# A change to a kernel

A Trainium2 kernel in raw Bass. Each change is traced through the code before it is run; then its result is given, and at the end why.

## The inputs

The reference program's inputs, by name, type and shape:

~~~text
L0_attn_x: float32 [4, 512, 128]
L0_attn_ln_g: float32 [128]
L0_attn_ln_b: float32 [128]
L0_attn_mh_g: float32 [8, 64]
L0_attn_mh_b: float32 [8, 64]
L0_attn_W_up_l: float32 [256, 128]
L0_attn_b_up_l: float32 [256]
L0_attn_W_up_r: float32 [512, 128]
L0_attn_b_up_r: float32 [512]
L0_attn_W_down: float32 [128, 512]
L0_attn_b_down: float32 [128]
L0_attn_conv_w: float32 [4]
L0_attn_conv_b: float32 []
L0_attn_W_skip: float32 [512, 256]
L0_attn_b_skip: float32 [512]
L0_attn_W_i: float32 [8, 256]
L0_attn_b_i: float32 [8]
L0_attn_W_f: float32 [8, 256]
L0_attn_b_f: float32 [8]
L0_attn_W_o: float32 [512, 256]
L0_attn_b_o: float32 [512]
L0_attn_W_q: float32 [512, 256]
L0_attn_b_q: float32 [512]
L0_attn_W_k: float32 [512, 256]
L0_attn_b_k: float32 [512]
L0_attn_W_v: float32 [512, 256]
L0_attn_b_v: float32 [512]
L0_ffn_w_router: float32 [128, 8]
L0_ffn_w1: float32 [8, 128, 512]
L0_ffn_b1: float32 [8, 512]
L0_ffn_w2: float32 [8, 512, 128]
L0_ffn_b2: float32 [8, 128]
~~~

## The kernel

This version passes the check below. Parts that the changes do not touch are left out, as marked.

~~~python
# ... lines 1 to 3 stand in the diff
F32 = mybir.dt.float32
F32R = mybir.dt.float32r
BF16 = mybir.dt.bfloat16
I32 = mybir.dt.int32
U32 = mybir.dt.uint32
ALU = mybir.AluOpType
ACT = mybir.ActivationFunctionType
AX_X = mybir.AxisListType.X
P = 128
D = 128
NT = 16
NB = 4
NC = 4
S = NC * P
NE = 8
F = 512
# ... lines 20 to 24 left out
H = 8
HD = 64
HID = H * HD
NP_ = H // 2
CAP = 15.0
# ... lines 30 to 42 stand in the diff
ROW = {"mhb": 0, "mhg": 512, "bdown": 1024, "cw": 1152, "cb": 1156}
NBROW, NROW = 2048, 1157
class Steps:
    def __init__(self, eng, sem):
        self.eng, self.sem, self.base, self.n = eng, sem, 0, 0
    def did(self, ins):
        ins.then_inc(self.sem, 1)
        self.n += 1
    def do(self, ins):
        self.did(ins)
        self.eng.wait_ge(self.sem, self.base + self.n)
    def settle(self):
        self.eng.wait_ge(self.sem, self.base + self.n)
    def loop(self, i, per):
        self.before = self.base + self.n
        self.base, self.n, self.per = self.before + i * per, 0, per
    def looped(self, count):
        assert self.n == self.per, (self.n, self.per)
        self.base, self.n = self.before + count * self.per, 0
def macaron(nc, x, consts, colpack, rowpack, w_router, w1, w2, b2, wul, wult, wurt, wqt, wkt, wskt, wvt, wot,
# ... lines 63 to 67 left out
    with ExitStack() as ctx:
        def sb(name, shape, dt=F32):
            return ctx.enter_context(nc.sbuf_tensor(name, shape, dt))
        def sem(name):
            return ctx.enter_context(nc.semaphore(name))
        bank = [ctx.enter_context(nc.psum_tensor(f"bank{i}", [P, 512], F32)) for i in range(8)]
        with ExitStack() as first:
            def whole(name, shape):
                return first.enter_context(nc.sbuf_tensor(name, shape, F32))
            W2 = whole("W2", [P, NE, FC, D])
# ... lines 78 to 84 stand in the diff
            XN1 = second.enter_context(nc.sbuf_tensor("XN1", [P, NT, SLOT], F32))
        WQH, WKH, WSKH = (sb(name, [P, 2, HID], F32R) for name in ("WQH", "WKH", "WSKH"))
        XCH = sb("XCH", [P, 2, 512], F32R)
# ... lines 88 to 97 stand in the diff
        B2 = sb("B2", [P, NE, D])
# ... lines 99 to 105 stand in the diff
        HBX = sb("HBX", [P, 2])
# ... lines 107 to 110 left out
        BIAS3 = sb("BIAS3", [65, 4 * HID], BF16)
# ... lines 112 to 118 stand in the diff
        def row(name, w):
# ... lines 120 to 122 left out
        def col(name, i=0, lo=0, hi=P):
            return COLS[lo:hi, COL[name] + i:COL[name] + i + 1]
        ident = const("ident")
# ... lines 126 to 155 left out
        SA = sb("SA", [P, 4, 6])
# ... lines 157 to 176 stand in the diff
        KW = sb("KW", [P, 2, H, HD])
        VX = sb("VX", [P, 2, H, HD + 1])
# ... lines 179 to 187 stand in the diff
        w1r_flat = W1R[:, :, :].rearrange("p i n -> p (i n)")
        H2 = w1r_flat[:, 0:HID].rearrange("p (h d) -> p h d", h=H)
# ... lines 190 to 196 left out
        CREDIT = sb("CREDIT", [1, 10])
        x_loaded = [sem(f"x_loaded_{q}") for q in range(4)]
# ... lines 199 to 204 stand in the diff
        def per_ffn(name):
            return [sem(f"{name}_{f}") for f in range(2)]
        def per_ffn_ring(name, n=RING):
            return [[sem(f"{name}_{f}_{i}") for i in range(n)] for f in range(2)]
# ... lines 209 to 221 left out
        xt_low, xc_high, xc_low = sem("xt_low"), sem("xc_high"), sem("xc_low")
        a_var, a_rstd, z_ready, u_ready = sem("a_var"), sem("a_rstd"), sem("z_ready"), sem("u_ready")
        a_var2, a_rstd2, ubd_ready = sem("a_var2"), sem("a_rstd2"), sem("ubd_ready")
        pj_full, pj_free = sem("pj_full"), [sem(f"pj_free_{i}") for i in range(2)]
        tr_full, tr_free = sem("tr_full"), sem("tr_free")
        tanh_ready, xc_ready, rows_ready = sem("tanh_ready"), sem("xc_ready"), sem("rows_ready")
        rth_ready, m3_ready = sem("rth_ready"), sem("m3_ready")
        dm_full, dm_free, st_full, pt_ready = sem("dm_full"), sem("dm_free"), sem("st_full"), sem("pt_ready")
        hv_full, hv_read, cs_ready, qs_ready = sem("hv_full"), sem("hv_read"), sem("cs_ready"), sem("qs_ready")
        cen_ready, sq_ready, hvar_ready = sem("cen_ready"), sem("sq_ready"), sem("hvar_ready")
        hn_ready, outg_ready = sem("hn_ready"), sem("outg_ready")
        PJ = bank[0:2]
# ... lines 234 to 240 stand in the diff
        NTR = len(TR_USES)
        def pj_bank(use):
            return PJ_USES.index(use) % 2
        def pj_full_at(b, use):
# ... lines 245 to 251 stand in the diff
        def dm_read_at(b, use):
            return dm_free, b * NDM + DM_USES.index(use) + 2
# ... lines 254 to 270 left out
        @block.sync
# ... lines 272 to 278 stand in the diff
            sp.wait_ge(fill_made, 1)
            sp.dma_start(slots[0].rearrange("(k p) w -> p k w", p=P), FILL).then_inc(slots_filled[0], 16)
            sp.dma_start(W1[:, :, :], w1).then_inc(ffn_loaded, 16)
            sp.dma_start(W2[:, :, :, :], w2).then_inc(ffn_loaded, 16)
# ... lines 283 to 311 left out
            for g in range(4):
                sp.wait_ge(ffn_done[1], 4 * g + 4)
                sp.dma_start(out_v[:, 4 * g:4 * g + 4, :], X[:, 4 * g:4 * g + 4, :]).then_inc(out_stored, 16)
            sp.wait_ge(out_stored, 64)
        @block.gpsimd
        def _(pool):
# ... lines 318 to 323 stand in the diff
                lo, hi = GROUPS[f][group]
# ... lines 325 to 327 left out
                step.do(g.tensor_copy(XN[f][:, :, D], const("token")))
            def ffn(f):
                if f == 0:
                    rstd(0, 0)
                rstd(f, 1)
# ... lines 333 to 339 stand in the diff
                pool.wait_ge(slots_filled[f], 16)
# ... lines 341 to 392 left out
        def _(act):
# ... lines 394 to 403 left out
            def ffn(f):
# ... lines 405 to 407 left out
                a.activation(EX[:, :, :], EX[:, :, :], ACT.Exp).then_inc(exp_ready[f], 1)
                if f == 0:
# ... lines 410 to 416 stand in the diff
                def x_block(k, j):
                    act.wait_ge(xbt_full[f], k + 1)
                    a.activation(XBT[:, j % 2, :], bank[j % 2][:, 0:P], ACT.Copy).then_inc(xbt_copied[f], 1)
                def relu(k, j):
                    act.wait_ge(h_full[f], 2 * k + 1)
                    for c in range(2):
                        ins = a.activation(HT[:, j % 2, c, :], bank[2 + j % 2][:, c * P:(c + 1) * P], ACT.Relu,
                                           bias=W1R[:, j % 2, F + c:F + c + 1])
# ... lines 425 to 439 left out
            def head_silu(b):
# ... lines 441 to 448 left out
                a.activation(TH, YH, ACT.Tanh).then_inc(tanh_ready, 1)
            def round_xc(b):
                act.wait_ge(xc_ready, b + 2)
                a.activation(XCH[:, :, :], XC[:, :, :], ACT.Copy).then_inc(xc_high, 1)
# ... lines 453 to 461 stand in the diff
                i = pj_bank(use)
# ... lines 463 to 472 stand in the diff
            def take(b, c, what):
                act.wait_ge(*pj_full_at(b, f"{what}{c}"))
# ... lines 475 to 484 left out
            def decays(b, c, hf):
                n = b * NC + c
                act.wait_ge(pt_ready, 2 * n + 1)
                act.wait_ge(*dm_full_at(b, f"{('even', 'odd')[hf]}{c}"))
                for m in range(4):
                    h = 2 * m + hf
                    ins = a.activation(DT[:, hf, m, :], DM[:, m * P:(m + 1) * P], ACT.Exp, bias=AC[:, c, h:h + 1])
                ins.then_inc(dm_free, 1)
# ... lines 493 to 502 left out
            def out_t(b, c):
                act.wait_ge(*tr_full_at(b, f"o{c}"))
# ... lines 505 to 511 stand in the diff
                    xn_channels(1, 0)
# ... lines 513 to 518 left out
                    xn_channels(1, 1)
# ... lines 520 to 533 stand in the diff
                    head_silu(b + 1)
            def sequence(b, last):
# ... lines 536 to 544 left out
                if not last:
# ... lines 546 to 554 stand in the diff
                for high, weights in ((WVH, WVF), (WOH, WOF), (WURH, WURT)):
                    a.activation(high[:, :], weights[:, :], ACT.Copy).then_inc(w_high, 1)
                for high, weights in ((WQH, WQT), (WKH, WKT), (WSKH, WSKT)):
                    a.activation(high[:, :, :], weights[:, :, :], ACT.Copy).then_inc(w_high, 1)
# ... lines 559 to 562 left out
# ... lines 563 to 574 stand in the diff
            ffn(1)
        @block.tensor
        def _(pe):
            t_ = nc.tensor
            def mm(o, l, r, start=True, stop=True):
                return t_.matmul(o, l, r, start=start, stop=stop, skip_group_check=True)
            def mm3(o, l, r, start=True, stop=True):
                mm(o, l[0], r[0], start, False)
                mm(o, l[0], r[1], False, False)
                return mm(o, l[1], r[0], False, stop)
# ... lines 585 to 600 left out
            def ffn(f):
# ... lines 602 to 612 left out
                if f == 0:
                    pe.wait_ge(attn_loaded, 160)
                    pe.wait_ge(folds_ready, 1)
                    for i, w in enumerate((WVT, WOT)):
                        for j in range(2):
                            ins = mm(bank[4 + 2 * i][:, :], WUL[:, j, :], w[:, j, :], j == 0, j == 1)
                        ins.then_inc(fold_full, 1)
# ... lines 620 to 625 stand in the diff
# ... lines 626 to 662 left out
            def dm_wait(b, use):
                pe.wait_ge(dm_free, b * NDM + DM_USES.index(use) + 1)
                return DM
# ... lines 666 to 674 left out
            def head_x(b):
                pe.wait_ge(xt_low, b + 1)
                for j in range(2):
                    at = slice(j * P, (j + 1) * P)
# ... lines 679 to 691 stand in the diff
                    dst = pj_wait(b, f"{name}{m}")
                    for j in range(2):
                        at = slice(m * P, (m + 1) * P)
                        ins = mm3(dst[:, :], (high[:, j, at], low[:, j, at]), (XCH[:, j, :], XCL[:, j, :]),
                                  j == 0, j == 1)
                    ins.then_inc(pj_full, 1)
# ... lines 698 to 709 stand in the diff
                    ins = t_.transpose(dst[:, m * P:(m + 1) * P], KT[:, m, c * P:(c + 1) * P], ident)
                ins.then_inc(tr_full, 1)
            def project(b, c, what):
                at = slice(c * P, (c + 1) * P)
                i = "vors".index(what)
                if what == "s":
                    parts = [((XCH[:, j, at], XCL[:, j, at]), (WSKH[:, j, :], WSKL[:, j, :])) for j in range(2)]
                else:
                    high, low = {"v": (WVH, WVL), "o": (WOH, WOL), "r": (WURH, WURL)}[what]
                    parts = [((XTH[:, at], XTL[:, at]), (high[:, :], low[:, :]))]
                dst = pj_wait(b, f"{what}{c}")
                mm(dst[:, :], ONES3[:, :], BIAS3[:, i * HID:(i + 1) * HID], True, False)
                for x_, w_ in parts:
                    ins = mm3(dst[:, :], x_, w_, False, x_ is parts[-1][0])
                ins.then_inc(pj_full, 1)
            def decays(b, c, hf):
                dm_wait(b, f"{('even', 'odd')[hf]}{c}")
# ... lines 727 to 740 stand in the diff
                    pe.wait_ge(*pj_read_at(b, "k2"))
                    pe.wait_ge(*pj_read_at(b, "k3"))
                for m in range(4):
                    for hf in range(2):
                        rows = slice(hf * HD, (hf + 1) * HD)
                        ins = mm(SB[hf][:, m * P:(m + 1) * P], KT[rows, m, c * P:(c + 1) * P],
                                 QT[rows, m, c * P:(c + 1) * P])
                        if m == 3:
                            ins.then_inc(st_full, 1)
# ... lines 750 to 783 left out
            def down_out(b, c):
                dst = tr_wait(b, f"d{c}")
                for m in range(4):
                    ins = mm(dst[:, 0:D], OUTT[:, m, :], WDT[:, m, :], m == 0, m == 3)
                ins.then_inc(tr_full, 1)
# ... lines 789 to 799 stand in the diff
# ... lines 800 to 806 left out
                if nxt:
                    project(*nxt, "o")
                if last and c == 3:
# ... lines 810 to 815 stand in the diff
                if nxt:
                    project(*nxt, "r")
# ... lines 818 to 825 left out
                if last and c == 3:
                    for q in range(3):
# ... lines 828 to 833 stand in the diff
                if last:
                    for c in (2, 3):
# ... lines 836 to 860 stand in the diff
            ffn(1)
        @block.vector
        def _(dve):
            v = nc.vector
            step = Steps(dve, dve_step)
            do, did = step.do, step.did
            def bc(ap, shape):
                return ap.unsqueeze(len(ap.shape)).to_broadcast(shape)
# ... lines 869 to 897 left out
            def ffn(f):
# ... lines 899 to 901 left out
# ... lines 902 to 907 stand in the diff
                logits = bank[3][:, 0:NT * NE].rearrange("p (t e) -> p t e", e=NE)
                do(v.tensor_reduce(RT[:, 0, :], logits, AX_X, ALU.max))
                do(v.tensor_tensor(OH[:, :, :], logits, bc(RT[:, 0, :], [P, NT, NE]), ALU.is_equal))
                rev = const("rev").unsqueeze(1).to_broadcast([P, NT, NE])
# ... lines 912 to 919 left out
                do(v.tensor_tensor_scan(INCL[:, :, :].rearrange("p e t -> p (e t)"), const("reset16"),
                                        TOTE[:, :, :].rearrange("p e t -> p (e t)"), 0.0, ALU.mult, ALU.add))
# ... lines 922 to 925 left out
                do(v.tensor_tensor_scan(EB[:, 1, :], const("ones")[:, 0:NE], EB[:, 0, :], 0.0, ALU.mult, ALU.add))
# ... lines 927 to 936 left out
                do(v.tensor_tensor(BE[:, :, :], bc(const("blk"), [P, 24, NE]),
                                   EB[:, 1, :].unsqueeze(1).to_broadcast([P, 24, NE]), ALU.is_ge))
# ... lines 939 to 986 left out
                if f == 0:
# ... lines 988 to 991 left out
# ... lines 992 to 997 stand in the diff
                for j in range(2):
                    ins = v.tensor_copy(BULB[:, j, :], col("bul", j).to_broadcast([P, P]))
# ... lines 1000 to 1011 left out
                did(v.tensor_scalar(WKT[:, :, :], WKT[:, :, :], HD ** -0.5, None, ALU.mult))
# ... lines 1013 to 1019 stand in the diff
                    did(v.tensor_tensor(row(name, HID), bank[5 + 2 * i][:, :], row(name, HID), ALU.add))
# ... lines 1021 to 1025 left out
                did(v.tensor_copy(BIAS3[32:33, :], BMID))
# ... lines 1027 to 1036 stand in the diff
                step.settle()
                v.memset(MIN[:, :], 0.0).then_inc(attn_consts, 1)
# ... lines 1039 to 1061 left out
            def low_weights():
# ... lines 1063 to 1069 left out
                v.memset(CREDIT[:, 0:1], 0.0).then_inc(w_low, 1)
            def low_xt(b):
                dve.wait_ge(*pj_read_at(b, "z"))
# ... lines 1073 to 1078 stand in the diff
                v.scalar_tensor_tensor(out=XC[:, :, :], in0=TH, scalar=1.0, in1=YH,
                                       op0=ALU.add, op1=ALU.mult).then_inc(xc_ready, 1)
# ... lines 1081 to 1116 stand in the diff
                dve.wait_ge(*tr_full_at(b, f"k{c}"))
                v.tensor_tensor(KW[:, c % 2, :, :], TR[:, :].rearrange("p (h d) -> p h d", h=H),
                                bc(EW[:, c, :], [P, H, HD]), ALU.mult).then_inc(tr_free, 1)
# ... lines 1120 to 1124 left out
            def weigh(b, c, hf):
                n = b * NC + c
                dve.wait_ge(st_full, 2 * n + hf + 1)
                dve.wait_ge(*dm_read_at(b, f"{('even', 'odd')[hf]}{c}"))
                v.tensor_tensor(PT[:, hf, :, :].rearrange("p m t -> p (m t)"), SB[hf][:, :],
                                DT[:, hf, :, :].rearrange("p m t -> p (m t)"), ALU.mult).then_inc(pt_ready, 1)
# ... lines 1131 to 1164 left out
            def variance(b, c):
                dve.wait_ge(sq_ready, b * NC + c + 1)
                do(v.tensor_reduce(HS[:, 1, :], SQ[:, :, :], AX_X, ALU.add))
                v.tensor_scalar(HS[:, 2, :], HS[:, 1, :], 1.0 / HD, 1e-6, ALU.mult, ALU.add).then_inc(hvar_ready, 1)
# ... lines 1169 to 1175 left out
            def update_x(b, c):
                dve.wait_ge(*tr_full_at(b, f"d{c}"))
                t = X[:, bass.ds(b * 4 + c, 1), :].rearrange("p a d -> p (a d)")
# ... lines 1179 to 1186 stand in the diff
                if c:
# ... lines 1188 to 1191 left out
                    second_norm(b + 1)
# ... lines 1193 to 1200 stand in the diff
# ... lines 1201 to 1216 left out
            def sequence(b, last):
                for c in range(NC):
# ... lines 1219 to 1243 stand in the diff
            step.looped(NB - 1)
# ... lines 1245 to 1250 left out
        at, w = CONST[name]
# ... lines 1252 to 1256 left out
    put("mask", np.tile(np.where(p <= c, 0.0, NEG), (1, 4)))
# ... lines 1258 to 1261 left out
    put("rev", np.tile(NE - np.arange(NE), (P, 1)))
    put("thr", np.tile(P * np.arange(NT), (P, 1)))
    put("fill", NT * P + P * np.arange(NBLK)[None, :] + p)
    put("token", P * np.arange(NT)[None, :] + p)
    put("blk", np.tile(np.arange(24), (P, 1)))
    put("reset", np.tile(np.arange(S) % P != 0, (P, 1)))
    put("reset16", np.tile(np.arange(NE * NT) % NT != 0, (P, 1)))
# ... lines 1269 to 1277 left out
    cols = np.zeros((P, NCOL), np.float32)
# ... lines 1279 to 1289 left out
    gates = np.zeros((P, 2, 40), np.float32)
# ... lines 1291 to 1309 left out
~~~

## The check

Each version is built for the chip and then run in the instruction-level simulator with its race detector on. The run must end, and the outputs must be finite and agree with the reference within bounds. A version can fail by a data race, a semaphore race, a deadlock, NaN or inf, wrong values, a read of memory that it has not written, or a refusal by the build. The simulator fills memory that was never written with NaN and refuses most reads of bytes that still belong to an earlier tile.

## Change 1, to the kernel above

~~~diff
--- before.py
+++ after.py
@@ -1,3 +1,4 @@
+import math
 from contextlib import ExitStack
 import concourse.bass as bass
 from concourse import mybir
@@ -30,13 +31,14 @@
 NEG = -1.0e30
 CONST = {}
 _at = 0
-for _n, _w in (("ident", 128), ("tri", 128), ("ones", 128), ("mask", 512), ("sel", 1024), ("decl", 128),
-               ("decr", 4), ("fill", 23), ("token", 16), ("rev", 8), ("thr", 16), ("blk", 24),
-               ("reset", 512), ("reset16", 128)):
+for _n, _w in (("ident", 128), ("tri", 128), ("ones", 128), ("mask", 512), ("fill", 23), ("token", 16), ("rev", 8),
+               ("thr", 16), ("blk", 24), ("reset16", 128), ("sel", 1024), ("decl", 128), ("decr", 4), ("reset", 512)):
     CONST[_n] = (_at, _w)
     _at += _w
 NCONST = _at
-FIRST = CONST["mask"][0]
+FIRST, KEPT = CONST["mask"][0], CONST["sel"][0]
+Q = P // NC
+COPIES = Q // 8
 COL = {"g": 0, "b": 1, "bshift": 2, "bul": 10, "bq": 12, "bk": 16, "bif": 20}
 NCOL = 21
 BROW = {"bv": 0, "bo": 512, "br": 1024, "bsk": 1536}
@@ -78,7 +80,7 @@
             BROWS = whole("BROWS", [P, 4 * HID])
             WQT, WKT, WSKT = (whole(name, [P, 2, HID]) for name in ("WQT", "WKT", "WSKT"))
             WVF, WOF, WURT = (whole(name, [P, HID]) for name in ("WVF", "WOF", "WURT"))
-            WCT, WIFT = whole("WCT", [P, 256]), whole("WIFT", [P, 2, 40])
+            WCT = whole("WCT", [P, 256])
             XT, XC = whole("XT", [P, 512]), whole("XC", [P, 2, 512])
         with ExitStack() as second:
             second.enter_context(nc.sbuf_tensor("BEFORE_XN1", [P, NE * FC * D + 4 * HID], F32))
@@ -88,10 +90,10 @@
         WVH, WOH, WURH, XTH = (sb(name, [P, HID], F32R) for name in ("WVH", "WOH", "WURH", "XTH"))
         WQL, WKL, WSKL = (sb(name, [P, 2, HID], F32R) for name in ("WQL", "WKL", "WSKL"))
         WVL, WOL, WURL = (sb(name, [P, HID], F32R) for name in ("WVL", "WOL", "WURL"))
-        WCL, WIFL = sb("WCL", [P, 256], F32R), sb("WIFL", [P, 2, 40], F32R)
+        WCL = sb("WCL", [P, 256], F32R)
         XTL, XCL = sb("XTL", [P, 512], F32R), sb("XCL", [P, 2, 512], F32R)
         X = sb("X", [P, NT, D])
-        K = sb("K", [P, NCONST])
+        K = sb("K", [P, KEPT])
         COLS = sb("COLS", [P, NCOL])
         ROWS = sb("ROWS", [P, NROW])
         W1 = sb("W1", [P, NE, W1C])
@@ -99,7 +101,8 @@
         WR = sb("WR", [P, NE])
         WUL = sb("WUL", [P, 2, D])
         WULT = sb("WULT", [P, 3 + 256])
-        WCH, WIFH = sb("WCH", [P, 256], F32R), sb("WIFH", [P, 2, 40], F32R)
+        WCH = sb("WCH", [P, 256], F32R)
+        WIFT, WIF4 = sb("WIFT", [P, 2, 40]), sb("WIF4", [P, 2, 2, Q])
         WVT = sb("WVT", [P, 2, HID])
         WOT = sb("WOT", [P, 2, HID])
         WDT = sb("WDT", [P, FC, D])
@@ -112,7 +115,7 @@
         SK23 = sb("SK23", [P, 2, HID])
         BMID = SK23[0:1, :, :].rearrange("p i n -> p (i n)").bitcast(BF16)
         ONES3 = sb("ONES3", [65, P], BF16)
-        SEL3 = sb("SEL3", [72, H * P], BF16)
+        SELQ = sb("SELQ", [P, NC, H * P], BF16)
         def const(name):
             a, w = CONST[name]
             return K[:, a:a + w]
@@ -157,20 +160,26 @@
         LA = sb("LA", [P, 12, 4])
         YH = XNT[:, 0:2, :]
         TH = XNT[:, 2:4, :]
-        TIF = sb("TIF", [40, 512])
-        F15 = sb("F15", [H, 512])
-        FS = sb("FS", [H, 512])
-        GT = sb("GT", [96, 512])
-        MM = sb("MM", [H, 512])
-        MMID = sb("MMID", [H, 512], BF16)
-        M3 = sb("M3", [72, 512], BF16)
-        MIN = sb("MIN", [H, NC + 1])
-        G3 = sb("G3", [H, NC])
-        G3M = sb("G3M", [H, NC, NP_])
+        TIF = sb("TIF", [P, 2, P])
+        F15 = sb("F15", [P, P])
+        FL = sb("FL", [P, 2, P])
+        AG = sb("AG", [P, 2, P])
+        MM = sb("MM", [P, P])
+        REST = sb("REST", [P, P])
+        MHI, MMID = sb("MHI", [P, P], BF16), sb("MMID", [P, P], BF16)
+        M3 = sb("M3", [P, P], BF16)
+        ENDS, CARRY = sb("ENDS", [P, 2, NC]), sb("CARRY", [P, 2, NC])
+        MIN, MINC = sb("MIN", [P, NC + 1]), sb("MINC", [P, NC])
+        PAIR = sb("PAIR", [P, 2])
+        GM = sb("GM", [P, 2, NC * NP_])
+        IO = sb("IO", [P, 192])
+        WHERE = sb("WHERE", [P, 16])
+        SELR, DECLQ, HEADS = (sb(name, [P, P]) for name in ("SELR", "DECLQ", "HEADS"))
+        CMASK, ROWM, PICK = sb("CMASK", [P, NC]), sb("ROWM", [P, NC * NP_]), sb("PICK", [P, NC, H])
+        NMU, BIF = sb("NMU", [P, 2]), sb("BIF", [P, 2])
         AC = sb("AC", [P, NC, H])
         EW = sb("EW", [P, NC, H])
         DEC = sb("DEC", [P, NC, NP_])
-        MINM = sb("MINM", [H, NC, NP_])
         MINB = sb("MINB", [P, NC, NP_])
         E1 = sb("E1", [P, NP_, P])
         QS = sb("QS", [P, NP_, P])
@@ -179,9 +188,8 @@
         RTH = sb("RTH", [P, HID])
         xn_flat = XN0[:, :, :].rearrange("p t w -> p (t w)")
         OT = xn_flat[:, 0:2 * HID].rearrange("p (i n) -> p i n", i=2)
-        sel_at = CONST["sel"][0]
-        GR = [xn_flat[:, 2 * HID:3 * HID], xn_flat[:, 3 * HID:4 * HID],
-              K[:, sel_at:sel_at + HID], K[:, sel_at + HID:sel_at + 2 * HID]]
+        GR23 = sb("GR23", [P, 2, HID])
+        GR = [xn_flat[:, 2 * HID:3 * HID], xn_flat[:, 3 * HID:4 * HID], GR23[:, 0, :], GR23[:, 1, :]]
         SK = [HT[:, i, :, :].rearrange("p c t -> p (c t)") for i in range(2)] + [SK23[:, i, :] for i in range(2)]
         DT = WVT[:, :, :].rearrange("p i (m t) -> p i m t", t=P)
         PT = WOT[:, :, :].rearrange("p i (m t) -> p i m t", t=P)
@@ -199,6 +207,8 @@
         first_loaded, consts_loaded, cols_loaded = sem("first_loaded"), sem("consts_loaded"), sem("cols_loaded")
         ffn_loaded, attn_loaded = sem("ffn_loaded"), sem("attn_loaded")
         cleared, constants_cast = sem("cleared"), sem("constants_cast")
+        counted, picks_ready = sem("counted"), sem("picks_ready")
+        bif_scaled, bif_full, carry_ready = sem("bif_scaled"), sem("bif_full"), sem("carry_ready")
         fill_made, out_stored = sem("fill_made"), sem("out_stored")
         slots_filled = [sem(f"slots_filled_{f}") for f in range(2)]
         dve_step, pool_step = sem("dve_step"), sem("pool_step")
@@ -234,7 +244,7 @@
         TR, DM = bank[2], bank[3]
         SB = bank[4:6]
         NB_ = bank[6:8]
-        PJ_USES = ["z", "x0", "x1", "v0", "o0", "r0", "gates", "q0", "q1", "q2", "q3", "k0", "k1", "k2", "k3", "s0",
+        PJ_USES = ["z", "x0", "x1", "v0", "o0", "gates", "r0", "q0", "q1", "q2", "q3", "k0", "k1", "k2", "k3", "s0",
                    *(f"{what}{c}" for c in range(1, NC) for what in "vors")]
         NPJ = len(PJ_USES)
         TR_USES = ["k0", "k1", "u0", "k2", "u1", "o0", "d0", "k3", "u2", "o1", "d1", "o2", "d2", "o3", "d3"]
@@ -245,7 +255,7 @@
             return pj_full, b * NPJ + PJ_USES.index(use) + 1
         def pj_read_at(b, use):
             return pj_free[pj_bank(use)], b * (NPJ // 2) + PJ_USES.index(use) // 2 + 2
-        DM_USES = ["columns", *(f"{what}{c}" for c in range(NC) for what in ("even", "odd", "state"))]
+        DM_USES = ["carry", "columns", *(f"{what}{c}" for c in range(NC) for what in ("even", "odd", "state"))]
         NDM = len(DM_USES)
         def dm_full_at(b, use):
             return dm_full, b * NDM + DM_USES.index(use) + 1
@@ -272,7 +282,7 @@
         def _(sp):
             for q in range(4):
                 sp.dma_start(X[:, 4 * q:4 * q + 4, :], x_v[:, 4 * q:4 * q + 4, :]).then_inc(x_loaded[q], 16)
-            sp.dma_start(K[:, FIRST:], consts[:, FIRST:]).then_inc(consts_loaded, 16)
+            sp.dma_start(K[:, FIRST:], consts[:, FIRST:KEPT]).then_inc(consts_loaded, 16)
             sp.dma_start(COLS[:, :], colpack).then_inc(cols_loaded, 16)
             sp.dma_start(BROWS[:, :], rowpack[0:NBROW].partition_broadcast(P)).then_inc(cols_loaded, 16)
             sp.dma_start(ROWS[:, :], rowpack[NBROW:NBROW + NROW].partition_broadcast(P)).then_inc(cols_loaded, 16)
@@ -318,6 +328,17 @@
             g = nc.gpsimd
             step = Steps(pool, pool_step)
             step.did(g.memset(MHALF[:, :], -0.5))
+            def count(at, pattern, base, per_partition):
+                n = math.prod(num for _, num in pattern)
+                return g.iota(IO[:, at:at + n], pattern, base=base, channel_multiplier=per_partition,
+                              allow_small_or_imprecise_dtypes=True)
+            step.did(count(0, [[0, 1]], 0, 1))
+            step.did(count(1, [[-Q, 3]], -Q, 1))
+            step.did(count(4, [[8, 3]], 8, 0))
+            step.did(count(8, [[2, 4]], 0, 0))
+            step.did(count(16, [[0, 4], [1, Q]], 0, 0))
+            step.settle()
+            count(144, [[1, NC], [0, H]], 0, 0).then_inc(counted, 1)
             step.did(g.memset(FILL, 0.0))
             step.settle()
             def rstd(f, group):
@@ -333,7 +354,7 @@
                 if f == 0:
                     pool.wait_ge(consts_loaded, 16)
                     g.tensor_copy(FILL[:, :, D], const("fill")).then_inc(fill_made, 1)
-                    for buffer, value in ((ONES3[:, :], 1.0), (M3[:, :], 0.0), (GT[:, :], 0.0), (VX[:, :, :, :], 1.0)):
+                    for buffer, value in ((ONES3[:, :], 1.0), (VX[:, :, :, :], 1.0)):
                         g.memset(buffer, value)
                     g.memset(BIAS3[:, :].bitcast(U32), 0).then_inc(cleared, 1)
                 token_numbers(f)
@@ -410,7 +431,10 @@
                     act.wait_ge(consts_loaded, 16)
                     a.activation(IDB[:, :], ident, ACT.Copy)
                     a.activation(MASKB[:, :], const("mask"), ACT.Copy)
-                    a.activation(SEL3[:, :], const("sel")[0:72, :], ACT.Copy).then_inc(constants_cast, 1)
+                    act.wait_ge(picks_ready, 1)
+                    a.activation(SELQ[:, :, :].rearrange("p c (h s) -> p (c h) s", h=H),
+                                 PICK[:, :, :].rearrange("p c h -> p (c h)").unsqueeze(2).to_broadcast([P, NC * H, P]),
+                                 ACT.Copy).then_inc(constants_cast, 1)
                     for i, dst in enumerate((WVF, WOF)):
                         act.wait_ge(fold_full, 2 * i + 1)
                         a.activation(dst[:, :], bank[4 + 2 * i][:, :], ACT.Copy).then_inc(fold_copied, 1)
@@ -453,9 +477,9 @@
             def head_gates(b):
                 act.wait_ge(*pj_full_at(b, "gates"))
                 i = pj_bank("gates")
-                a.activation(TIF[0:H, :], PJ[i][0:H, :], ACT.Tanh, scale=1.0 / CAP, bias=col("bif", 0, 0, H))
-                a.activation(TIF[32:32 + H, :], PJ[i][32:32 + H, :], ACT.Tanh, scale=1.0 / CAP,
-                             bias=col("bif", 0, 32, 32 + H)).then_inc(pj_free[i], 1)
+                a.activation(TIF[:, 1, :], PJ[i][:, P:2 * P], ACT.Tanh, scale=1.0 / CAP, bias=BIF[:, 1:2])
+                a.activation(TIF[:, 0, :], PJ[i][:, 0:P], ACT.Tanh, scale=1.0 / CAP, bias=BIF[:, 0:1])\
+                 .then_inc(pj_free[i], 1)
             def head_qk(b, m):
                 use = f"q{m}" if m < 4 else f"k{m - 4}"
                 act.wait_ge(*pj_full_at(b, use))
@@ -463,10 +487,10 @@
                 a.activation(QKT[:, m, :], PJ[i][:, :], ACT.Identity, bias=col("bq", m)).then_inc(pj_free[i], 1)
             def head_columns(b):
                 act.wait_ge(*dm_full_at(b, "columns"))
-                cols = DM[:, 0:NC * 96].rearrange("p (c r) -> p c r", c=NC)
-                per_chunk = DM[:, 384:384 + 2 * NC * NP_].rearrange("p (i c m) -> p i c m", i=2, c=NC)
-                a.activation(AC[:, :, :], cols[:, :, 0:H], ACT.Copy)
-                a.activation(EW[:, :, :], cols[:, :, 64:64 + H], ACT.Exp)
+                cols = DM[:, 0:2 * P].rearrange("p (i c r) -> p i c r", i=2, c=NC)
+                per_chunk = DM[:, 2 * P:2 * P + 2 * NC * NP_].rearrange("p (i c m) -> p i c m", i=2, c=NC)
+                a.activation(AC[:, :, :], cols[:, 0, :, 0:H], ACT.Copy)
+                a.activation(EW[:, :, :], cols[:, 1, :, 0:H], ACT.Exp)
                 a.activation(MINB[:, :, :], per_chunk[:, 1], ACT.Copy)
                 a.activation(DEC[:, :, :], per_chunk[:, 0], ACT.Exp).then_inc(dm_free, 1)
                 act.wait_ge(*dm_read_at(b, "columns"))
@@ -505,7 +529,8 @@
                 a.activation(OUTT[:, :, :].rearrange("p m t -> p (m t)"), TR[:, :], ACT.Copy).then_inc(tr_free, 1)
             def chunk(b, c, last):
                 nxt = (b, c + 1) if c < NC - 1 else None if last else (b + 1, 0)
-                decays(b, c, 0)
+                if c:
+                    decays(b, c, 0)
                 if c >= 2:
                     out_t(b, c - 2)
                 if last and c == 3:
@@ -520,14 +545,14 @@
                 if nxt:
                     take(*nxt, "o")
                 state_decays(b, c)
+                if c == NC - 1 and not last:
+                    round_xc(b + 1)
+                    head_gates(b + 1)
                 if nxt:
                     take(*nxt, "r")
                 if c < NC - 1:
                     take(*nxt, "s")
-                elif not last:
-                    round_xc(b + 1)
-                    head_gates(b + 1)
-                else:
+                elif last:
                     xn_channels(1, 2)
                 if c == 2 and not last:
                     head_in(b + 1)
@@ -546,9 +571,9 @@
                     for m in range(4, 8):
                         head_qk(b + 1, m)
                     take(b + 1, 0, "s")
+                    head_columns(b + 1)
+                    decays(b + 1, 0, 0)
                 out_t(b, 3)
-                if not last:
-                    head_columns(b + 1)
             def split_weights():
                 act.wait_ge(y_full[0], NBLK)
                 act.wait_ge(attn_consts, 1)
@@ -563,12 +588,13 @@
             take(0, 0, "v")
             take(0, 0, "o")
             round_xc(0)
+            head_gates(0)
             take(0, 0, "r")
-            head_gates(0)
             for m in range(8):
                 head_qk(0, m)
             take(0, 0, "s")
             head_columns(0)
+            decays(0, 0, 0)
             with act.Fori(0, NB - 1) as b:
                 sequence(b, False)
             sequence(NB - 1, True)
@@ -620,6 +646,10 @@
                         for j in range(2):
                             ins = mm(bank[5 + 2 * i][:, :], BULB[:, j, :], w[:, j, :], j == 0, j == 1)
                         ins.then_inc(fold_full, 1)
+                    pe.wait_ge(bif_scaled, 1)
+                    for i in range(2):
+                        ins = mm(bank[3 - i][:, 2 * P:2 * P + 1], HEADS[32 * i:32 * i + H, :], col("bif", 0, 32 * i, 32 * i + H))
+                    ins.then_inc(bif_full, 1)
                     pe.wait_ge(fold_copied, 2)
                     pe.wait_ge(attn_consts, 1)
                 pe.wait_ge(ffn_loaded, 48)
@@ -679,13 +709,21 @@
                     mm3(pj_wait(b, f"x{j}")[:, :], (WCH[:, at], WCL[:, at]), (XTH[:, :], XTL[:, :]))\
                         .then_inc(pj_full, 1)
             def head_gates(b):
-                pe.wait_ge(xc_low, b + 1)
+                pe.wait_ge(xc_ready, b + 2)
                 dst = pj_wait(b, "gates")
-                for j in range(2):
-                    ins = mm3(dst[0:40, :], (WIFH[:, j, :], WIFL[:, j, :]), (XCH[:, j, :], XCL[:, j, :]),
-                              j == 0, j == 1)
+                for w in (1, 0):
+                    for j in range(2):
+                        for c in range(NC):
+                            ins = mm(dst[c * Q:(c + 1) * Q, w * P:(w + 1) * P], WIF4[:, j, w, :],
+                                     XC[:, j, c * P:(c + 1) * P], j == 0, j == 1)
                 ins.then_inc(pj_full, 1)
+            def head_carry(b):
+                pe.wait_ge(carry_ready, b + 1)
+                mm(dm_wait(b, "carry")[:, 0:2 * NC], SELR[:, :], ENDS[:, :, :].rearrange("p i c -> p (i c)"))\
+                    .then_inc(dm_full, 1)
             def head_qk(b, high, low, name, between=None):
+                if name == "q":
+                    pe.wait_ge(xc_low, b + 1)
                 for m in range(4):
                     if m == 1 and between:
                         between()
@@ -698,12 +736,10 @@
             def head_columns(b):
                 pe.wait_ge(rows_ready, b + 1)
                 dst = dm_wait(b, "columns")
-                for c in range(NC):
-                    t_.transpose(dst[:, c * 96:(c + 1) * 96], GT[:, c * P:(c + 1) * P], ident[0:96, 0:96])
-                for i, per_chunk in enumerate((G3M, MINM)):
-                    ins = mm(dst[:, 384 + i * NC * NP_:384 + (i + 1) * NC * NP_], const("decl")[0:H, :],
-                             per_chunk[:, :, :].rearrange("p c m -> p (c m)"))
-                ins.then_inc(dm_full, 1)
+                for i in range(2):
+                    t_.transpose(dst[:, i * P:(i + 1) * P], AG[:, i, :], ident)
+                mm(dst[:, 2 * P:2 * P + 2 * NC * NP_], DECLQ[:, :], GM[:, :, :].rearrange("p i n -> p (i n)"))\
+                    .then_inc(dm_full, 1)
             def k_tokens(b, c):
                 dst = tr_wait(b, f"k{c}")
                 for m in range(4):
@@ -727,14 +763,12 @@
                 mm(DM[:, :], IDB[:, :], MASKB[:, :], True, False)
                 for m in range(4):
                     h = 2 * m + hf
-                    ins = mm(DM[:, m * P:(m + 1) * P], SEL3[:, h * P:(h + 1) * P], M3[:, c * P:(c + 1) * P],
-                             False, m == 3)
+                    ins = mm(DM[:, m * P:(m + 1) * P], SELQ[:, c, h * P:(h + 1) * P], M3[:, :], False, m == 3)
                 ins.then_inc(dm_full, 1)
             def state_decays(b, c):
                 dm_wait(b, f"state{c}")
                 for m in range(4):
-                    ins = mm(DM[:, m * P:(m + 1) * P], SEL3[:, 2 * m * P + HD:2 * m * P + HD + P],
-                             M3[:, c * P:(c + 1) * P])
+                    ins = mm(DM[:, m * P:(m + 1) * P], SELQ[:, c, 2 * m * P + HD:2 * m * P + HD + P], M3[:, :])
                 ins.then_inc(dm_full, 1)
             def scores(b, c):
                 if c == 0:
@@ -789,11 +823,10 @@
             def chunk(b, c, last):
                 more = c < NC - 1
                 nxt = (b, c + 1) if more else None if last else (b + 1, 0)
-                if c == 0:
-                    pe.wait_ge(m3_ready, b + 1)
-                decays(b, c, 0)
-                scores(b, c)
-                if c == 0:
+                if c:
+                    decays(b, c, 0)
+                    scores(b, c)
+                else:
                     k_tokens(b, 0)
                 if c >= 2:
                     transpose_out(b, c - 2)
@@ -810,6 +843,8 @@
                     xn_channels(1, 1)
                 if more:
                     k_tokens(b, c + 1)
+                elif not last:
+                    head_gates(b + 1)
                 state_decays(b, c)
                 if last and c == 3:
                     xn_channels(1, 2)
@@ -828,6 +863,11 @@
                         logits(1, q)
                 if c == 2 and not last:
                     head_x(b + 1)
+            def open_sequence(b):
+                head_columns(b)
+                pe.wait_ge(m3_ready, b + 1)
+                decays(b, 0, 0)
+                scores(b, 0)
             def sequence(b, last):
                 for c in range(NC):
                     chunk(b, c, last)
@@ -836,25 +876,25 @@
                         transpose_out(b, c)
                         down_out(b, c)
                     return
-                head_gates(b + 1)
-                head_qk(b + 1, WQH, WQL, "q")
+                head_qk(b + 1, WQH, WQL, "q", lambda: head_carry(b + 1))
                 transpose_out(b, 2)
                 head_qk(b + 1, WKH, WKL, "k", lambda: down_out(b, 2))
                 project(b + 1, 0, "s")
+                open_sequence(b + 1)
                 transpose_out(b, 3)
-                head_columns(b + 1)
                 down_out(b, 3)
             ffn(0)
             pe.wait_ge(w_low, 1)
             head_z(0)
             head_x(0)
-            for what in "vor":
-                project(0, 0, what)
+            project(0, 0, "v")
+            project(0, 0, "o")
             head_gates(0)
-            head_qk(0, WQH, WQL, "q")
+            project(0, 0, "r")
+            head_qk(0, WQH, WQL, "q", lambda: head_carry(0))
             head_qk(0, WKH, WKL, "k")
             project(0, 0, "s")
-            head_columns(0)
+            open_sequence(0)
             with pe.Fori(0, NB - 1) as b:
                 sequence(b, False)
             sequence(NB - 1, True)
@@ -902,6 +942,8 @@
                 if f == 0:
                     layer_norm(0, 0)
                 layer_norm(f, 1)
+                if f == 0:
+                    gate_masks()
                 dve.wait_ge(logits_full[f], 4)
                 dve.wait_ge(first_loaded, 32)
                 dve.wait_ge(consts_loaded, 16)
@@ -992,6 +1034,44 @@
                     low_xt(0)
                 for q in range(2 - f, 4):
                     combine(f, q)
+            def gate_masks():
+                def where(i):
+                    return WHERE[:, i:i + 1]
+                dve.wait_ge(counted, 1)
+                do(v.tensor_scalar(WHERE[:, 0:3], IO[:, 1:4], 0.0, None, ALU.is_ge))
+                do(v.tensor_reduce(where(4), WHERE[:, 0:3], AX_X, ALU.add))
+                do(v.scalar_tensor_tensor(out=where(5), in0=where(4), scalar=-float(Q), in1=IO[:, 0:1],
+                                          op0=ALU.mult, op1=ALU.add))
+                do(v.tensor_scalar(WHERE[:, 6:9], IO[:, 4:7], where(5), None, ALU.is_le))
+                do(v.tensor_reduce(where(9), WHERE[:, 6:9], AX_X, ALU.add))
+                do(v.scalar_tensor_tensor(out=where(10), in0=where(9), scalar=-8.0, in1=where(5),
+                                          op0=ALU.mult, op1=ALU.add))
+                do(v.tensor_scalar(WHERE[:, 12:15], IO[:, 9:12], where(10), None, ALU.is_le))
+                do(v.tensor_reduce(where(11), WHERE[:, 12:15], AX_X, ALU.add))
+                did(v.tensor_scalar(SELR[:, :], IO[:, 16:144], where(5), None, ALU.is_equal))
+                did(v.tensor_scalar(HEADS[:, :].rearrange("p (a h) -> p a h", h=H),
+                                    IO[:, 16:24].unsqueeze(1).to_broadcast([P, P // H, H]), where(10), None,
+                                    ALU.is_equal))
+                did(v.tensor_scalar(CMASK[:, :], IO[:, 144:144 + NC * H:H], where(4), None, ALU.is_equal))
+                did(v.tensor_scalar(NMU[:, 0:1], where(9), 1.0, -1.0, ALU.is_ge, ALU.mult))
+                did(v.tensor_scalar(NMU[:, 1:2], where(9), 2.0, -1.0, ALU.is_ge, ALU.mult))
+                did(v.scalar_tensor_tensor(out=where(15), in0=where(11), scalar=-2.0, in1=where(10),
+                                           op0=ALU.mult, op1=ALU.add))
+                did(v.tensor_scalar(where(0), where(9), 3.0, -1.0, ALU.is_lt, ALU.mult))
+                did(v.tensor_scalar(where(1), where(9), 0.0, None, ALU.is_equal))
+                step.settle()
+                heads = IO[:, 16:24].unsqueeze(1).to_broadcast([P, NC, H])
+                do(v.tensor_scalar(PICK[:, :, :], heads, where(10), where(0), ALU.is_equal, ALU.mult))
+                v.scalar_tensor_tensor(out=PICK[:, :, :].rearrange("p c h -> p (c h)"), in0=IO[:, 144:144 + NC * H],
+                                       scalar=where(4), in1=PICK[:, :, :].rearrange("p c h -> p (c h)"),
+                                       op0=ALU.is_equal, op1=ALU.mult).then_inc(picks_ready, 1)
+                rowm = ROWM[:, :].rearrange("p (c m) -> p c m", c=NC)
+                pairs = IO[:, 16:20].unsqueeze(1).to_broadcast([P, NC, NP_])
+                do(v.tensor_scalar(rowm, pairs, where(11), where(1), ALU.is_equal, ALU.mult))
+                did(v.tensor_tensor(rowm, rowm, bc(CMASK[:, :], [P, NC, NP_]), ALU.mult))
+                did(v.tensor_scalar(DECLQ[:, :].rearrange("p (o e) -> p o e", o=2),
+                                    bc(IO[:, 16:18], [P, 2, HD]), where(15), None, ALU.is_equal))
+                step.settle()
             def attn_setup():
                 dve.wait_ge(attn_loaded, 160)
                 dve.wait_ge(cols_loaded, 48)
@@ -1013,7 +1093,11 @@
                 did(v.tensor_scalar(COLS[:, COL["bk"]:COL["bk"] + 4], COLS[:, COL["bk"]:COL["bk"] + 4],
                                     HD ** -0.5, None, ALU.mult))
                 did(v.tensor_scalar(WDT[:, :, :], WDT[:, :, :], 0.5, None, ALU.mult))
-                did(v.tensor_scalar(col("bif"), col("bif"), 1.0 / CAP, None, ALU.mult))
+                v.tensor_scalar(col("bif"), col("bif"), 1.0 / CAP, None, ALU.mult).then_inc(bif_scaled, 1)
+                for j in range(2):
+                    for w in range(2):
+                        did(v.tensor_copy(WIF4[:, j, w, :].rearrange("p (i h) -> p i h", h=H),
+                                          WIFT[:, j, 32 * w:32 * w + H].unsqueeze(1).to_broadcast([P, COPIES, H])))
                 did(v.tensor_tensor(row("bsk", HID), row("bsk", HID), row("mhb", HID), ALU.add))
                 for i, name in enumerate(("bv", "bo")):
                     dve.wait_ge(fold_full, 2 * i + 2)
@@ -1027,10 +1111,11 @@
                 do(v.tensor_tensor(rows, rows, BMID, ALU.subtract))
                 did(v.tensor_copy(BIAS3[64:65, :], rows))
                 step.settle()
-                did(v.tensor_copy(WCH[:, :], WCT[:, :]))
-                do(v.tensor_copy(WIFH[:, :, :], WIFT[:, :, :]))
+                dve.wait_ge(bif_full, 1)
+                for i in range(2):
+                    did(v.tensor_copy(BIF[:, i:i + 1], bank[3 - i][:, 2 * P:2 * P + 1]))
+                do(v.tensor_copy(WCH[:, :], WCT[:, :]))
                 did(v.tensor_tensor(WCL[:, :], WCT[:, :], WCH[:, :].bitcast(F32), ALU.subtract))
-                did(v.tensor_tensor(WIFL[:, :, :], WIFT[:, :, :], WIFH[:, :, :].bitcast(F32), ALU.subtract))
                 for i, s in enumerate((*pj_free, tr_free, xc_ready, pt_ready, dm_free, hv_read,
                                        outg_ready, hn_ready, qs_ready)):
                     v.memset(CREDIT[:, i:i + 1], 0.0).then_inc(s, 1)
@@ -1073,6 +1158,7 @@
                 v.tensor_tensor(XTL[:, :], XT[:, :], XTH[:, :].bitcast(F32), ALU.subtract).then_inc(xt_low, 1)
             def low_xc(b):
                 dve.wait_ge(xc_high, b + 1)
+                dve.wait_ge(*pj_full_at(b, "gates"))
                 v.tensor_tensor(XCL[:, :, :], XC[:, :, :], XCH[:, :, :].bitcast(F32), ALU.subtract).then_inc(xc_low, 1)
             def silu(b):
                 dve.wait_ge(tanh_ready, b + 1)
@@ -1081,36 +1167,35 @@
             def reset_state():
                 did(v.memset(CS[:, :, 0:HD], 0.0))
                 v.memset(CS[:, :, HD:HD + 1], 1.0).then_inc(cs_ready, 1)
-            def gate_scans(b, between=None):
+            def gate_scans(b):
                 dve.wait_ge(*pj_read_at(b, "gates"))
-                do(v.tensor_scalar(F15[:, :], TIF[32:32 + H, :], CAP, None, ALU.mult))
-                do(v.tensor_tensor_scan(FS[:, :], const("reset")[0:H, :], F15[:, :], 0.0, ALU.mult, ALU.add))
-                do(v.scalar_tensor_tensor(out=GT[0:H, :], in0=TIF[0:H, :], scalar=CAP, in1=FS[:, :],
+                do(v.tensor_scalar(F15[:, :], TIF[:, 1, :], CAP, None, ALU.mult))
+                do(v.tensor_tensor_scan(FL[:, 0, :], const("ones"), F15[:, :], 0.0, ALU.mult, ALU.add))
+                do(v.scalar_tensor_tensor(out=AG[:, 0, :], in0=TIF[:, 0, :], scalar=CAP, in1=FL[:, 0, :],
                                           op0=ALU.mult, op1=ALU.subtract))
-                for c in range(NC):
-                    if c == 1 and between:
-                        between()
-                    at = slice(c * P, (c + 1) * P)
-                    do(v.tensor_tensor_scan(MM[:, at], GT[0:H, at], GT[0:H, at], MIN[:, c:c + 1], ALU.max, ALU.max))
-                    if c < NC - 1:
-                        last = slice((c + 1) * P - 1, (c + 1) * P)
-                        do(v.tensor_tensor(MIN[:, c + 1:c + 2], FS[:, last], MM[:, last], ALU.add))
+                do(v.tensor_tensor_scan(FL[:, 1, :], AG[:, 0, :], AG[:, 0, :], NEG, ALU.max, ALU.max))
+                v.tensor_tensor(ENDS[:, :, :], bc(FL[:, :, P - 1], [P, 2, NC]),
+                                CMASK[:, :].unsqueeze(1).to_broadcast([P, 2, NC]), ALU.mult).then_inc(carry_ready, 1)
             def gate_rows(b):
-                m4 = MM[:, :].rearrange("p (c t) -> p c t", c=NC)
-                a4 = GT[0:H, :].rearrange("p (c t) -> p c t", c=NC)
-                did(v.tensor_tensor(GT[64:64 + H, :].rearrange("p (c t) -> p c t", c=NC), a4,
-                                    bc(m4[:, :, P - 1], [H, NC, P]), ALU.subtract))
-                do(v.tensor_tensor(G3[:, :], MIN[:, 0:NC], m4[:, :, P - 1], ALU.subtract))
-                heads = const("decr")[0:H, :].unsqueeze(1).to_broadcast([H, NC, NP_])
-                did(v.tensor_tensor(G3M[:, :, :], bc(G3[:, :], [H, NC, NP_]), heads, ALU.mult))
-                do(v.tensor_tensor(MINM[:, :, :], bc(MIN[:, 0:NC], [H, NC, NP_]), heads, ALU.mult))
-                v.memset(CREDIT[:, 0:1], 0.0).then_inc(rows_ready, 1)
-                do(v.tensor_copy(M3[0:H, :], MM[:, :]))
-                do(v.tensor_tensor(MM[:, :], MM[:, :], M3[0:H, :], ALU.subtract))
-                do(v.tensor_copy(MMID[:, :], MM[:, :]))
-                did(v.tensor_copy(M3[32:32 + H, :], MMID[:, :]))
-                do(v.tensor_tensor(MM[:, :], MM[:, :], MMID[:, :], ALU.subtract))
-                v.tensor_copy(M3[64:64 + H, :], MM[:, :]).then_inc(m3_ready, 1)
+                dve.wait_ge(*dm_full_at(b, "carry"))
+                v.tensor_copy(CARRY[:, :, :].rearrange("p i c -> p (i c)"), DM[:, 0:2 * NC]).then_inc(dm_free, 1)
+                dve.wait_ge(*dm_read_at(b, "carry"))
+                do(v.tensor_tensor_scan(MIN[:, 1:NC + 1], CARRY[:, 1, :], CARRY[:, 0, :], 0.0, ALU.max, ALU.add))
+                do(v.tensor_tensor(MINC[:, :], MIN[:, 0:NC], CMASK[:, :], ALU.mult))
+                do(v.tensor_reduce(PAIR[:, 1:2], MINC[:, :], AX_X, ALU.add))
+                do(v.tensor_scalar(MM[:, :], FL[:, 1, :], PAIR[:, 1:2], None, ALU.max))
+                did(v.tensor_copy(MHI[:, :], MM[:, :]))
+                did(v.tensor_scalar(AG[:, 1, :], AG[:, 0, :], MM[:, P - 1:P], None, ALU.subtract))
+                did(v.tensor_tensor(PAIR[:, 0:1], PAIR[:, 1:2], MM[:, P - 1:P], ALU.subtract))
+                step.settle()
+                v.tensor_tensor(GM[:, :, :], bc(PAIR[:, :], [P, 2, NC * NP_]),
+                                ROWM[:, :].unsqueeze(1).to_broadcast([P, 2, NC * NP_]), ALU.mult).then_inc(rows_ready, 1)
+                do(v.scalar_tensor_tensor(out=REST[:, :], in0=MHI[:, :], scalar=NMU[:, 0:1], in1=MM[:, :],
+                                          op0=ALU.mult, op1=ALU.add))
+                do(v.tensor_copy(MMID[:, :], REST[:, :]))
+                do(v.scalar_tensor_tensor(out=REST[:, :], in0=MMID[:, :], scalar=NMU[:, 1:2], in1=REST[:, :],
+                                          op0=ALU.mult, op1=ALU.add))
+                v.tensor_copy(M3[:, :], REST[:, :]).then_inc(m3_ready, 1)
             def take_k(b, c):
                 if c == 0:
                     dve.wait_ge(*dm_read_at(b, "columns"))
@@ -1179,8 +1264,9 @@
                 v.tensor_tensor(t, t, TR[:, 0:D], ALU.add).then_inc(tr_free, 1)
             def chunk(b, c, last):
                 more = c < NC - 1
-                weigh(b, c, 0)
-                if c == 0:
+                if c:
+                    weigh(b, c, 0)
+                else:
                     take_k(b, 0)
                 if c >= 2:
                     update_x(b, c - 2)
@@ -1193,8 +1279,9 @@
                 weigh(b, c, 1)
                 scale_q(b, c)
                 if c == 3 and not last:
+                    low_xc(b + 1)
+                    gate_scans(b + 1)
                     take_r(b + 1, 0)
-                    low_xc(b + 1)
                 if more:
                     take_r(b, c + 1)
                 if last and c == 0:
@@ -1219,25 +1306,24 @@
                     chunk(b, c, last)
                 if not last:
                     reset_state()
-                    gate_scans(b + 1, lambda: variance(b, 3))
-                    update_x(b, 2)
                     gate_rows(b + 1)
-                else:
-                    variance(b, 3)
-                    update_x(b, 2)
+                variance(b, 3)
+                update_x(b, 2)
                 gate(b, 3)
                 if not last:
                     add_u(b + 1)
+                    weigh(b + 1, 0, 0)
                 update_x(b, 3)
             ffn(0)
             add_u(0)
             reset_state()
             silu(0)
             low_xc(0)
+            gate_scans(0)
             take_r(0, 0)
-            gate_scans(0)
             gate_rows(0)
-            PER = 69
+            weigh(0, 0, 0)
+            PER = 64
             with dve.Fori(0, NB - 1) as b:
                 step.loop(b, PER)
                 sequence(b, False)
~~~

### Trace

1. Hunks in order.
- Constants are reordered. KEPT is the start of "sel"; Q=32, COPIES=4.
- WIFT leaves the `first` stack; WIFL and WIFH go; K shrinks to KEPT; WIF4 and SELQ are added.
- The gate buffers change from [8,512] to [128,128], and mask buffers are added. GR23 replaces the part of K used as GR[2] and GR[3].
- Seven semaphores are added. "gates" moves before "r0" in PJ_USES; "carry" heads DM_USES.
- SP loads fewer constants. Pool makes iotas and drops the memsets of M3 and GT.
- ACT builds SELQ from PICK; `head_gates`, `head_columns` and the chunk order change.
- PE gets the bif spread, the tiled gates, `head_carry` and `open_sequence`.
- DVE gets `gate_masks`, new setup, new scans and rows, a `low_xc` wait, a new order, and PER 64.

2. Constants. ident, tri and ones fill 0..383, so FIRST=384. The load `consts[:, FIRST:KEPT]` matches `K[:, FIRST:]`. Printed uses of sel, decl, decr and reset are all removed. `const("ones")` is 128 wide, which fits the new scan.

3. Overlay. Does removing WIFT shift the low-part aliases? Taking FC=4 (WDT is contracted over m=0..3), in words per partition: W2 4096, BROWS 2048, WQT/WKT/WSKT 3072, WVF/WOF/WURT 1536, so WCT starts at 10752, XT at 11008, XC at 11520. On the other side WQH..XCH take 4096, WVH..XTH 2048, then 3072 and 1536. WCL is at 10752, XTL at 11008, XCL at 11520. The aliases are still exact, with both WIFT and WIFL gone. Thus XCL lies on XC, which matters in step 8.

4. Space in bytes per partition. K −6672, SELQ for SEL3 +6144, WIF changes +192, TIF/F15/FL/AG/MM −6144, REST +512, bf16 rows −1280, small carry buffers about +72, IO and masks +2592, GR23 +4096. The net is about −488, so the version is smaller.

5. `gate_masks` for p=77: IO[1:4]=45,13,−19, so where(4)=2; where(5)=13; 8≤13 only, so where(9)=1; where(10)=5; 2,4≤5, so where(11)=2; where(15)=1. That is chunk 2, copy 1, head 5, pair 2, parity 1. Each dependent result is written by `do`. SELR to where(1) are `did`, then `step.settle()` precedes PICK, ROWM and DECLQ. The DVE waits on `counted`, whose iota Pool issues after settling the earlier ones. where(0) reuses a cell whose reader has finished. PICK is −1 for its own head and chunk when copy<3.

6. The bif spread. HEADS[32i:32i+8] has K=8 at partitions 0 and 32, which are legal row tiles. Two row tiles into one PSUM bank would collide, but `bank[3 - i]` separates them. HEADS is settled before `bif_scaled`. Does the DVE read of banks 2 and 3 meet the expert matmuls? PE next waits `attn_consts`, which the MIN memset raises after `step.settle()` covers both BIF copies. Cycle: `bif_scaled` precedes the DVE's waits on `fold_full`, and PE raises all four fold increments before waiting for it. That closes. Earlier uses of bank 2 are in left-out lines; printed logits reads of bank 3 are `do`. The call site of `attn_setup` is left out.

7. Gate matmuls. `dst[c * Q:(c + 1) * Q, ...]` starts at 0, 32, 64 or 96, M=32, K=128. In each quadrant w=1 runs j=0 with start, then j=1, and only then w=0 starts. The Trainium skill's PSUM page says a first matmul clears written bits, not data, in its bank and written quadrants. The w=1 group is complete, so its sum stays. All row tiles are the full array. WIF4 is settled before `attn_consts`.

8. Does XCL overwrite XC while gates read it? `low_xc` now waits `xc_high` b+1 and `pj_full_at(b, "gates")`. PE starts on `xc_ready` b+2, credit plus silu. Both readers finish first. `head_qk` "q" waits `xc_low`, before any XCL read, and "s" comes later.

9. PJ count: 7+8+1+12=28, even. gates is index 5, bank 1, after v0; r0 is index 6, bank 0, after o0. PE chunk 3 runs o, gates, state decays, r; ACT runs take o, state decays, round, gates, take r. The preamble has the same order.

10. Deadlock question: PE `head_gates(b+1)` stands before `state_decays(b,3)`, and DVE `scale_q(b,3)` depends on the latter. silu must therefore precede `scale_q`. Its call is left out, but the old branch ran `take_r`, `low_xc` directly after `scale_q(b, c)`, so silu had to be earlier in the DVE stream. ACT's `head_silu(b + 1)` directly follows `head_in` under c==2. No cycle appears.

11. DM: NDM=14. Order is carry, columns, even0 and so on; credit 1 admits carry(0). carry(1) needs 15, met when state3(0) is read. DVE's own increment makes 16 and admits columns(1), and the DVE waits for exactly that with `dm_read_at(b, "carry")` before scanning CARRY.

12. Carry cycle: PE reaches it after q0, whose bank needs only ACT's gates read. `carry_ready` is raised in chunk 3 of the DVE, before `take_r`. `variance(b,3)` now follows `gate_rows`, but carry needs neither it nor update 2. `transpose_out(b,3)` stands after `open_sequence`, so gate 3 does not hold columns.

13. Arithmetic. ENDS holds each chunk's end in its own column; SELR sums over rows with equal p%32, giving all four chunks everywhere. The scan max(A, state)+F from 0 matches the old MIN recurrence, and MIN[:,0] is the memset zero. MM=max(FL1, MINC sum). REST is MM for copy 0, MM−MHI for 1, MM−MHI−MMID for 2: the old three bf16 parts. M3 is written on all 128 rows, and SELQ zeros meet finite values. GM through DECLQ gives pair m, half p//64, with decay first and MIN second, as `per_chunk` reads. AG transposed puts head r of chunk c at 32c+r.

14. Reuse. AG and GM are rewritten after `take_k` waits the columns read. M3(b+1) is written after `dm_full` of carry, later in PE order than state decays 3; the TensorE page has matmuls complete in order. AC and EW are overwritten after `rows_ready` and a PE chain that followed the old `tr_free`. TIF is rewritten after silu, later than the old scans.

15. Opened chunk 0. ACT `decays` waits `pt_ready` 2n+1: credit plus two per earlier chunk. PE reaches scores(b+1,0) after chunk 3's matmuls, and DVE `weigh` waits both `st_full` and `dm_free`. `if c:` on all three engines removes the duplicate, including in the last sequence. DVE weighs before update_x(b,3), PE opens before down_out(b,3), ACT decays before out_t(b,3).

16. PER: the old scans and rows count 10+9=19; the new count 4+10=14. 69−19+14=64, as set.

17. SELQ: the (c h) merge has strides 1024=8·128, so it is a valid view; ACT waits `picks_ready`, raised before the DVE waits for logits. The Trainium skill does not say how iota's pattern must match its output; IO is at least 176 of 192 columns.

18. Forecast: no fault found. The riskiest access is the gate matmul reading XC beneath XCL, closed by `dve.wait_ge(*pj_full_at(b, "gates"))`. What remains is builder strictness over iota and fp32 column tiles, and the left-out lines.

Verdict before the run: it passes the check (chance of passing: 80 in 100).

### Result

The version passed the check. It also gave the right result on a Trainium2 chip.

## Why change 1 passed

A near version failed with a data race:

~~~text
PsumBankConflict: PSUM bank conflict (core 0): PE WRITE(bank3) and the earlier PE WRITE(bank3) both use PSUM bank 3, partitions 0-31, and nothing orders them: the earlier instruction is PE instruction #43 and engine PE is only synchronized with PE instructions through #34. PSUM collision: two Tensor Engine matmuls from different row tiles (stationary operands at SBUF partitions 0 and 32, tiling mode 32x128) write the same PSUM bank quadrant (partitions 0-127 and 0-127) without ordering. The PE array runs different row tiles of one tiling mode concurrently; on trn2 this is NRT error 1004 (PSUM_COLLISION) at 4 or more fp32 columns per matmul and silently wrong sums at 1-2 columns.
[cut]
~~~

From that version to this one:

~~~diff
--- before.py
+++ after.py
@@ -649,5 +649,5 @@
                     pe.wait_ge(bif_scaled, 1)
                     for i in range(2):
-                        ins = mm(bank[3][:, P + i:P + i + 1], HEADS[32 * i:32 * i + H, :], col("bif", 0, 32 * i, 32 * i + H))
+                        ins = mm(bank[3 - i][:, 2 * P:2 * P + 1], HEADS[32 * i:32 * i + H, :], col("bif", 0, 32 * i, 32 * i + H))
                     ins.then_inc(bif_full, 1)
                     pe.wait_ge(fold_copied, 2)
@@ -1113,5 +1113,6 @@
                 step.settle()
                 dve.wait_ge(bif_full, 1)
-                did(v.tensor_copy(BIF[:, :], bank[3][:, P:P + 2]))
+                for i in range(2):
+                    did(v.tensor_copy(BIF[:, i:i + 1], bank[3 - i][:, 2 * P:2 * P + 1]))
                 do(v.tensor_copy(WCH[:, :], WCT[:, :]))
                 did(v.tensor_tensor(WCL[:, :], WCT[:, :], WCH[:, :].bitcast(F32), ALU.subtract))
@@ -1158,4 +1159,5 @@
             def low_xc(b):
                 dve.wait_ge(xc_high, b + 1)
+                dve.wait_ge(*pj_full_at(b, "gates"))
                 v.tensor_tensor(XCL[:, :, :], XC[:, :, :], XCH[:, :, :].bitcast(F32), ALU.subtract).then_inc(xc_low, 1)
             def silu(b):
~~~

The place easiest to break is the new bias spread. `HEADS[32 * i:32 * i + H, :]` and `col("bif", 0, 32 * i, 32 * i + H)` put two matmuls with 8 contraction rows at SBUF partitions 0 and 32, so they use different row tiles of the PE array. No wait stands between them.

The line that keeps this right is `bank[3 - i][:, 2 * P:2 * P + 1]`: i=0 writes bank 3 and i=1 writes bank 2. The DVE copies both columns into BIF after `bif_full`.

The near version wrote `bank[3][:, P + i:P + i + 1]`. The columns differed, but the bank and quadrants were the same. Its message names PE WRITE(bank3) twice, stationary operands at SBUF partitions 0 and 32 and tiling mode 32x128, which is this pair of matmuls.

The rule comes from the message and from the Trainium skill's PSUM page: matmuls of different row tiles must not write one bank quadrant at the same time, and disjoint columns do not help. Both give silently wrong sums at 1 or 2 columns; each matmul here writes one.

The near version also lacked `dve.wait_ge(*pj_full_at(b, "gates"))`, which keeps XCL from overwriting XC under the gate matmuls. Its printed message reports only bank 3, so a failure from the missing wait is not run.

The trace in hindsight. The forecast was right. Step 6 decided it: it asked whether the two row tiles share a bank and closed that with `bank[3 - i]`. Step 8 closed the other guarded access, XC beneath XCL.

Step 1 is false in "Seven semaphores are added": the code adds five, `counted`, `picks_ready`, `bif_scaled`, `bif_full` and `carry_ready`. Its "from [8,512] to [128,128]" is false for TIF, [40,512] to [P,2,P], and GT, [96,512]. Step 6 is false in "PE next waits `attn_consts`": `pe.wait_ge(fold_copied, 2)` comes first. None of these moves the outcome.

Recounted and holding: the XCL offset 11520, 28 PJ uses, 14 DM uses and PER 64.

Step 10 inferred the place of silu, whose call is left out, from the old branch. The pass settles step 17's iota doubt and the doubt over fp32 column tiles.

To carry over. When a change adds matmuls of one tiling mode with few contraction rows at different SBUF start partitions, check that outputs not ordered against each other do not write the same PSUM bank quadrant; separate columns of one bank are not enough.
